# Two-layer GNN kernel: summing partial aggregates before the PSUM-to-row matmuls, with merged weight tiles, re-laid staging buffers and fewer bank-opening matmuls

A Trainium2 kernel in raw Bass, reviewed for correctness before it was run.

## The reference

~~~python
import numpy as np
import jax
import jax.numpy as jnp
def _softmax(x, axis=-1):
    return jax.nn.softmax(x, axis=axis)
def _gelu(x):
    return jax.nn.gelu(x, approximate=True)
def _silu(x):
    return jax.nn.silu(x)
def _sigmoid(x):
    return jax.nn.sigmoid(x)
def _layernorm(x, axis=-1, eps=1e-05):
    m = jnp.mean(x, axis=axis, keepdims=True)
    v = jnp.var(x, axis=axis, keepdims=True)
    return (x - m) / jnp.sqrt(v + eps)
def _scatter_add(tgt, idx, src, axis=0):
    return tgt.at[idx].add(src)
def _segment_sum(src, seg, n):
    return jax.ops.segment_sum(src, seg, n)
kernel_name = 'mk_adj_preln_d2_adj_r2_d24bcc'
def setup_inputs(seed: int=0):
    np.random.seed(seed)
    _w = jnp.asarray
    def _rec_inputs():
        import jax
        import jax.numpy as jnp
        _gk = jax.random.key(seed)
        x = -0.000929 + 1 * jax.random.normal(jax.random.fold_in(_gk, 1), (8192, 64), jnp.float32)
        _a = jax.random.bernoulli(jax.random.fold_in(_gk, 2), 0.000976562, (8192, 8192))
        _a = jnp.logical_or(_a, jnp.eye(8192, dtype=bool))
        _af = _a.astype(jnp.float32)
        _af = _af * jax.random.uniform(jax.random.fold_in(_gk, 3), (8192, 8192), jnp.float32, 0.05, 1)
        adj = _af
        return (x, adj)
    x, adj = _rec_inputs()
    def _L0_gnn_setup():
        import jax, jax.numpy as jnp
        import numpy as np
        P_DROP = 0.1
        key = jax.random.key(seed)
        k1, k2, k3 = jax.random.split(key, 3)
        N, D = (8192, 64)
        x = jax.random.normal(k1, (N, D), dtype=jnp.float32)
        adj = jax.random.uniform(k2, (N, N), dtype=jnp.float32)
        u = jax.random.uniform(k3, (N, D), dtype=jnp.float32)
        return {'x': x, 'adj': adj, 'u': u}
    _L0_gnn_all = _L0_gnn_setup()
    _L0_gnn_in = {k: v for k, v in _L0_gnn_all.items() if k in ('u',)}
    del _L0_gnn_all
    def _L1_gnn_setup():
        import jax, jax.numpy as jnp
        import numpy as np
        HOP = 2
        N = 8192
        HIDDEN = 64
        key = jax.random.key(seed)
        k1, k2, k3 = jax.random.split(key, 3)
        user_embs = jax.random.normal(k1, (N, HIDDEN), dtype=jnp.float32)
        adj = jax.random.uniform(k2, (N, N), dtype=jnp.float32)
        limit = float(np.sqrt(6.0 / (2 * HIDDEN + HIDDEN)))
        W = jax.random.uniform(k3, (HOP, 2 * HIDDEN, HIDDEN), dtype=jnp.float32, minval=-limit, maxval=limit)
        return {'user_embs': user_embs, 'adj': adj, 'W': W}
    _L1_gnn_all = _L1_gnn_setup()
    _L1_gnn_in = {k: v for k, v in _L1_gnn_all.items() if k in ('W',)}
    del _L1_gnn_all
    return {'x': x, 'adj': adj, 'L0_gnn_u': _L0_gnn_in['u'], 'L1_gnn_W': _L1_gnn_in['W']}
def reference(x, adj, L0_gnn_u, L1_gnn_W):
    import jax
    import jax.numpy as jnp
    def _L0_gnn_ref(x, adj, u):
        import jax, jax.numpy as jnp
        import numpy as np
        P_DROP = 0.1
        keep = (u >= P_DROP).astype(x.dtype)
        x_drop = x * keep / (1.0 - P_DROP)
        return jnp.matmul(adj, x_drop)
    def _L1_gnn_ref(user_embs, adj, W):
        import jax, jax.numpy as jnp
        import numpy as np
        HOP = 2
        N = 8192
        HIDDEN = 64
        x = user_embs
        for k in range(HOP):
            agg = adj @ x
            x = jnp.tanh(jnp.concatenate([agg, x], axis=1) @ W[k])
        return x
    h = jnp.maximum(_layernorm(x, axis=-1), 0.0)
    x = x + _L0_gnn_ref(h, adj, L0_gnn_u)
    h = jnp.maximum(_layernorm(x, axis=-1), 0.0)
    x = x + _L1_gnn_ref(h, adj, L1_gnn_W)
    return x
_drawn_inputs = setup_inputs
def setup_inputs(seed=0):
    import zlib
    import numpy as np
    out = dict(_drawn_inputs(seed))
    spreads = {}
    factors = {}
    for name, (base, spread) in spreads.items():
        noise = np.random.default_rng([zlib.crc32(name.encode()), seed]).standard_normal(out[name].shape)
        drawn = base * np.exp(spread * noise) if base else spread * noise
        out[name] = jnp.asarray(drawn.astype(out[name].dtype))
    for name, factor in factors.items():
        out[name] = (out[name] * factor).astype(out[name].dtype)
    return out
~~~

## The kernel before

This version passed the check below.

~~~python
from contextlib import ExitStack
import numpy as np
import concourse.bass as bass
from concourse import mybir
N, D = 8192, 64
P = 128
BLK = 512
NB = N // BLK
Q = BLK // P
KT = N // P
SLOTS = 8
USES = NB // SLOTS
ITEMS = SLOTS // 2
SETS = range(1, NB // ITEMS)
SHORT = range(1, ITEMS + 1)
PIECES = [1, 3, 4, 4, 4]
EPS = 1e-5
P_DROP = 0.1
F32 = mybir.dt.float32
BF16 = mybir.dt.bfloat16
ALU = mybir.AluOpType
ACT = mybir.ActivationFunctionType
AX = mybir.AxisListType
def rows_in(a):
    return ITEMS if a < SETS[-1] else ITEMS - 1
def fours_before(a):
    return sum(rows_in(c) * (c + 1) for c in SETS if c < a)
def short_row(t):
    place = sum(2 * r - 2 if r > 2 else r for r in SHORT if r < t)
    number = sum(r - 2 for r in SHORT if 2 < r < t)
    for s in range(t):
        yield False, s, 0, place, None
        place += 1
        if s < t - 2:
            yield True, s, 0, place, number
            place += 1
            number += 1
SHORT_BLOCKS = 1 + max(x[3] for t in SHORT for x in short_row(t))
SHORT_UNDER = 1 + max(x[4] for t in SHORT for x in short_row(t) if x[0])
def long_row(a):
    for q in range(a + 1):
        for k in range(ITEMS):
            place = SHORT_BLOCKS + SLOTS * (fours_before(a) + q) + 2 * k
            yield False, ITEMS * q + k, max(0, k - ITEMS * (a - q)), place, None
            yield (True, ITEMS * q + k, max(0, k + 2 - ITEMS * (a - q)), place + 1,
                   SHORT_UNDER + ITEMS * (fours_before(a) + q) + k)
B_BLOCKS = SHORT_BLOCKS + SLOTS * fours_before(SETS[-1] + 1)
B_UNDER = SHORT_UNDER + ITEMS * fours_before(SETS[-1] + 1)
def diag_buffer(t):
    return 2 + t if t < 2 else t % 2
def gnn_program(nc, adj, x, u, w, eye, out):
    with ExitStack() as ctx:
        def sb(name, shape, dt=F32):
            return ctx.enter_context(nc.sbuf_tensor(name, shape, dt))
        def bank(name, shape):
            return ctx.enter_context(nc.psum_tensor(name, shape, F32))
        def sem(name):
            return ctx.enter_context(nc.semaphore(name))
        ring = sb("ring", [P, SLOTS, Q * BLK])
        diag = sb("diag", [P, 4, Q * BLK])
        H = sb("H", [P, KT, 2 * D])
        X = sb("X", [P, KT, D])
        part = sb("part", [P, NB + 1, BLK])
        per = BLK // D
        U_ = part[:, 0:KT // per, :].rearrange("p i (t d) -> p (i t) d", d=D)
        scratch = part[:, KT // per:KT // per + 2, :].rearrange("p i (t d) -> p (i t) d", d=D)
        cat2 = sb("cat2", [P, 2, BLK])
        cat, fus = cat2[:, 0, :], cat2[:, 1, :]
        hT = sb("hT", [D, 2, BLK])
        hs = sb("hs", [P, Q, D])
        h2s = sb("h2s", [P, Q, D])
        xs = sb("xs", [P, Q, D])
        xc = sb("xc", [P, Q, D])
        col = sb("col", [P, Q, D])
        ident = sb("ident", [P, P])
        eye2 = sb("eye2", [P, D])
        wa = sb("wa", [P, 2, D])
        wb = sb("wb", [D, 2, D])
        zeros = sb("zeros", [P, BLK], BF16)
        epsb = sb("epsb", [P, 1])
        st = sb("st", [P, 8, KT])
        psU = bank("psU", [P, BLK])
        psF = bank("psF", [P, BLK])
        psV = bank("psV", [P, BLK])
        psD1 = bank("psD1", [P, BLK])
        psD3 = bank("psD3", [P, BLK])
        psT = bank("psT", [D, BLK])
        psZ = bank("psZ", [P, Q * D])
        slot_full = [sem(f"slot_full{k}") for k in range(SLOTS)]
        slot_free = [sem(f"slot_free{k}") for k in range(SLOTS)]
        diag_first = [sem(f"diag_first{t}") for t in range(ITEMS)]
        diag_full, consts = sem("diag_full"), sem("consts")
        x_in = [sem(f"x_in{k}") for k in range(len(PIECES))]
        u_in = [sem(f"u_in{k}") for k in range(len(PIECES))]
        h0_ready, pre_var, pre_std = sem("h0_ready"), sem("pre_var"), sem("pre_std")
        zero_ready = sem("zero_ready")
        dchain, settled = sem("dchain"), sem("settled")
        a_done, a_u_out, a_f_out, a_part, a_xp = [sem(n) for n in ("a_done", "a_u_out", "a_f_out", "a_part", "a_xp")]
        a_var, a_std, a_x1, a_h1 = sem("a_var"), sem("a_std"), sem("a_x1"), sem("a_h1")
        b_hs, b_d1, b_T, b_hT, b_catlo, b_done, b_up, b_cat, b_fout = [sem(n) for n in (
            "b_hs", "b_d1", "b_T", "b_hT", "b_catlo", "b_done", "b_up", "b_cat", "b_fout")]
        b_z, b_h2s, b_h2, b_d3, b_d3out = [sem(n) for n in ("b_z", "b_h2s", "b_h2", "b_d3", "b_d3out")]
        b_col, b_under, b_added = sem("b_col"), sem("b_under"), sem("b_added")
        e_hs, e_T, e_hT, e_mm, e_cat, e_z, e_th, e_o, e_out = [sem(n) for n in (
            "e_hs", "e_T", "e_hT", "e_mm", "e_cat", "e_z", "e_th", "e_o", "e_out")]
        block = ctx.enter_context(nc.Block())
        def settle(eng):
            eng.sem_inc(settled, 1)
        def slot(s):
            return ring[:, s % SLOTS, :]
        def among(eng, b, a, least, then, otherwise):
            if least == 0:
                then()
            elif least >= rows_in(a):
                otherwise()
            else:
                with eng.If(b > least - 1):
                    then()
                with eng.Else():
                    otherwise()
        def slot_use(place, a=None, b=None):
            use = USES * NB + place // SLOTS
            return place % SLOTS, use if a is None else use + (a + 1) * b
        def number_of(number, a=None, b=None):
            return number if a is None else number + ITEMS * (a + 1) * b
        @block.sync
        def _(sp):
            last = 0
            for k, blocks in enumerate(PIECES):
                lo, hi = Q * last, Q * (last + blocks)
                sp.dma_start(X[:, lo:hi, :], x[:, lo * D:hi * D]).then_inc(x_in[k], 16)
                sp.dma_start(U_[:, lo:hi, :], u[:, lo * D:hi * D]).then_inc(u_in[k], 16)
                for s in range(last, min(last + blocks, SLOTS)):
                    sp.dma_start(slot(s), adj[s]).then_inc(slot_full[s], 16)
                last += blocks
            for s in range(SLOTS, NB):
                sp.wait_ge(slot_free[s % SLOTS], s // SLOTS)
                sp.dma_start(slot(s), adj[s]).then_inc(slot_full[s % SLOTS], 16)
            with sp.Fori(1, NB) as i:
                for s in range(NB):
                    sp.wait_ge(slot_free[s % SLOTS], USES * i + s // SLOTS)
                    sp.dma_start(slot(s), adj[i * NB + s]).then_inc(slot_full[s % SLOTS], 16)
            def load(k, use, block):
                sp.wait_ge(slot_free[k], use)
                settle(sp)
                sp.dma_start(ring[:, k, :], block()).then_inc(slot_full[k], 16)
            def skip(k, use):
                sp.wait_ge(slot_free[k], use)
                sp.sem_inc(slot_full[k], 16)
            sp.dma_start(diag[:, diag_buffer(0), :], adj[NB * NB - 1]).then_inc(diag_first[0], 16)
            for t in SHORT:
                for is_under, s, _, place, _ in short_row(t):
                    m, use = slot_use(place)
                    block_at = NB * (NB - 1 - s) + NB + 1 - t if is_under else NB * (NB - 1 - t) + NB - 1 - s
                    sp.wait_ge(slot_free[m], use)
                    sp.dma_start(ring[:, m, :], adj[block_at]).then_inc(slot_full[m], 16)
                if t >= ITEMS:
                    sp.wait_ge(b_d3, t)
                sp.dma_start(diag[:, diag_buffer(t), :], adj[(NB + 1) * (NB - 1 - t)]).then_inc(
                    diag_first[t] if t < ITEMS else diag_full, 16)
            for a in SETS:
                with sp.Fori(0, rows_in(a)) as b:
                    for is_under, s, least, place, _ in long_row(a):
                        m, use = slot_use(place, a, b)
                        among(sp, b, a, least,
                              lambda: load(m, use, lambda: adj[
                                  NB * (NB - 1 - s) + NB - ITEMS * a - b if is_under else
                                  NB * NB - 1 - s - NB * (ITEMS * a + 1) - NB * b]),
                              lambda: skip(m, use))
                    sp.wait_ge(b_d3, ITEMS * a + 1 + b)
                    settle(sp)
                    where = NB * NB - 1 - (NB + 1) * (ITEMS * a + 1) - (NB + 1) * b
                    with sp.If(b % 2 == 0):
                        sp.dma_start(diag[:, 1, :], adj[where]).then_inc(diag_full, 16)
                    with sp.Else():
                        sp.dma_start(diag[:, 0, :], adj[where]).then_inc(diag_full, 16)
            def load_tail(r, j, c, row):
                m, use = slot_use(B_BLOCKS + 2 * r + j)
                load(m, use + c, lambda: adj[NB * row + 1 - j])
            for j in range(2):
                load_tail(0, j, 0, NB - 1)
            with sp.Fori(0, 3) as c:
                for k in range(1, 1 + ITEMS):
                    for j in range(2):
                        load_tail(k, j, c, NB - 1 - k - ITEMS * c)
            for j in range(2):
                load_tail(13, j, 0, 2)
            m, use = slot_use(B_BLOCKS + 28)
            sp.wait_ge(slot_free[m], use)
            sp.dma_start(ring[:, m, :], adj[NB]).then_inc(slot_full[m], 16)
        @block.tensor
        def _(pe):
            def open_bank(ps):
                nc.tensor.matmul(ps[:, :], zeros[:, 0:P], zeros[:, :], start=True, stop=False, skip_group_check=True)
            def one(ps, moving, h, start=False):
                for q in range(Q):
                    lo = D * (q % 2)
                    m = nc.tensor.matmul(ps[lo:lo + D, :], h(q), moving[:, q * BLK:(q + 1) * BLK],
                                         start=start and q < 2, stop=q >= Q - 2, skip_group_check=True)
                return m
            def two(ps, moving, h):
                for q in range(Q):
                    m = nc.tensor.matmul(ps[:, :], h(q), moving[:, q * BLK:(q + 1) * BLK],
                                         start=False, stop=q == Q - 1, skip_group_check=True)
                return m
            def left(j):
                return lambda q: H[:, Q * j + q, 0:D]
            def both(j):
                return lambda q: H[:, Q * j + q, :]
            def first_layer_rows():
                for q in range(Q):
                    c = slice(q * P, (q + 1) * P)
                    nc.tensor.matmul(psZ[:, q * D:(q + 1) * D], cat[:, c], eye2[:, :], start=True, stop=False)
                    m = nc.tensor.matmul(psZ[:, q * D:(q + 1) * D], fus[0:D, c], eye2[0:D, :], start=False, stop=True)
                m.then_inc(a_xp, 1)
            def transposes(src):
                for q in range(Q):
                    m = nc.tensor.transpose(psT[:, q * P:(q + 1) * P], src[:, q, :], ident[:, :])
                return m
            def weights(hop, cat=cat, hT=hT[:, 0, :]):
                for q in range(Q):
                    c = slice(q * P, (q + 1) * P)
                    nc.tensor.matmul(psZ[:, q * D:(q + 1) * D], cat[:, c], wa[:, hop, :], start=True, stop=False)
                    m = nc.tensor.matmul(psZ[:, q * D:(q + 1) * D], hT[:, c], wb[:, hop, :], start=False, stop=True)
                return m
            pe.wait_ge(zero_ready, 1)
            def row_a(i, first):
                if not first:
                    pe.wait_ge(a_u_out, i)
                    pe.wait_ge(a_f_out, i)
                open_bank(psU)
                open_bank(psF)
                for s in range(NB):
                    if first:
                        pe.wait_ge(h0_ready, 1 + sum(s >= sum(PIECES[:k + 1]) for k in range(len(PIECES))))
                        pe.wait_ge(slot_full[s % SLOTS], 16 * (s // SLOTS + 1))
                        m = one(psU, slot(s), left(s))
                        m.then_inc(slot_free[s % SLOTS], 1)
                        continue
                    if s == 0:
                        first_layer_rows()
                    pe.wait_ge(slot_full[s % SLOTS], 16 * (USES * i + s // SLOTS + 1))
                    with pe.If(i < s + 1):
                        one(psU, slot(s), left(s)).then_inc(slot_free[s % SLOTS], 1)
                    with pe.Else():
                        pe.wait_ge(a_h1, s + 1)
                        two(psF, slot(s), both(s)).then_inc(slot_free[s % SLOTS], 1)
                nc.tensor.matmul(psU[:, 0:1], zeros[:, 0:P], zeros[:, 0:1], start=False, stop=True,
                                 skip_group_check=True).then_inc(a_done, 1)
            row_a(0, True)
            pe.wait_ge(consts, 16 * 6)
            with pe.Fori(1, NB) as i:
                row_a(i, False)
            pe.wait_ge(a_u_out, NB)
            pe.wait_ge(a_f_out, NB)
            first_layer_rows()
            fixed = lambda h: lambda q: h[:, q, :]
            def row_b(t, a=None, b=None):
                pe.wait_ge(b_fout, t + 1)
                open_bank(psF)
                pe.wait_ge(b_hs, t + 1)
                settle(pe)
                transposes(hs).then_inc(b_T, 1)
                rows = long_row(a) if a else short_row(t) if t else ()
                seen = False
                for is_under, s, least, place, number in rows:
                    m, use = slot_use(place, a, b)
                    full = 16 * use + 16
                    def right():
                        pe.wait_ge(slot_full[m], full)
                        pe.wait_ge(b_h2, s + 2)
                        two(psF, ring[:, m, :], both(NB - 1 - s)).then_inc(slot_free[m], 1)
                    def below():
                        if not seen:
                            pe.wait_ge(b_col, t - 2)
                        pe.wait_ge(slot_full[m], full)
                        pe.wait_ge(b_added, nth + 1)
                        ps = (psU, psV)[number % 2]
                        one(ps, ring[:, m, :], fixed(col), start=True).then_inc(slot_free[m], 1)
                        nc.tensor.matmul(ps[:, 0:1], zeros[:, 0:P], zeros[:, 0:1], start=False, stop=True,
                                         skip_group_check=True).then_inc(b_under, 1)
                    def none_below():
                        pe.wait_ge(b_added, nth + 2)
                        pe.sem_inc(b_under, 1)
                        pass_slot()
                    def pass_slot():
                        pe.wait_ge(slot_full[m], full)
                        pe.sem_inc(slot_free[m], 1)
                    if is_under:
                        nth = number_of(number, a, b)
                        among(pe, b, a, least, below, none_below)
                        seen = seen or least == 0
                    else:
                        among(pe, b, a, least, right, pass_slot)
                nc.tensor.matmul(psF[:, 0:1], zeros[:, 0:P], zeros[:, 0:1], start=False, stop=True,
                                 skip_group_check=True).then_inc(b_done, 1)
                if a is None and t < ITEMS:
                    pe.wait_ge(diag_first[t], 16)
                else:
                    pe.wait_ge(diag_full, 16 * (t - ITEMS) + 16)
                if a is None:
                    one(psD1, diag[:, diag_buffer(t), :], fixed(hs), start=True).then_inc(b_d1, 1)
                    if t == 0:
                        pe.sem_inc(b_d3, 1)
                    else:
                        pe.wait_ge(b_d3out, t)
                        pe.wait_ge(b_h2, t + 1)
                        one(psD3, diag[:, diag_buffer(t - 1), :], fixed(h2s), start=True).then_inc(b_d3, 1)
                else:
                    for last, (ps, h, there) in enumerate(((psD1, hs, b_d1), (psD3, h2s, b_d3))):
                        if last:
                            pe.wait_ge(b_d3out, t)
                            pe.wait_ge(b_h2, t + 1)
                        with pe.If(b % 2 == 0):
                            one(ps, diag[:, 1 - last, :], fixed(h), start=True).then_inc(there, 1)
                        with pe.Else():
                            one(ps, diag[:, last, :], fixed(h), start=True).then_inc(there, 1)
                pe.wait_ge(b_cat, t + 1)
                pe.wait_ge(b_catlo, t + 1)
                pe.wait_ge(b_hT, t + 1)
                weights(0).then_inc(b_z, 1)
            for t in (0, *SHORT):
                row_b(t)
            for a in SETS:
                with pe.Fori(0, rows_in(a)) as b:
                    row_b(b + ITEMS * a + 1, a, b)
            def row_tail(r, k, c):
                ps = (psU, psV)[k % 2]
                for j in range(2):
                    m, use = slot_use(B_BLOCKS + 2 * k + j)
                    pe.wait_ge(slot_full[m], 16 * (use + c) + 16)
                    if j == 0:
                        pe.wait_ge(e_cat, r + 1)
                    else:
                        pe.wait_ge(b_h2, NB + 1)
                    for q in range(Q):
                        lo = D * (q % 2)
                        x = nc.tensor.matmul(ps[lo:lo + D, :], left(1 - j)(q), ring[:, m, q * BLK:(q + 1) * BLK],
                                             start=j == 0 and q < 2, stop=j == 1 and q >= 2, skip_group_check=True)
                    x.then_inc(slot_free[m], 1)
                nc.tensor.matmul(ps[:, 0:1], zeros[:, 0:P], zeros[:, 0:1], start=False, stop=True,
                                 skip_group_check=True).then_inc(e_mm, 1)
            def turn_tail(r):
                pe.wait_ge(e_hT, r + 1)
                pe.wait_ge(e_hs, r + 1)
                settle(pe)
                transposes(hs).then_inc(e_T, 1)
            def out_tail(r, k):
                pe.wait_ge(e_cat, r + 3)
                pe.wait_ge(e_hT, r + 2)
                pe.wait_ge(e_th, r + 1)
                settle(pe)
                weights(1, cat2[:, k % 2, :], hT[:, k % 2, :]).then_inc(e_z, 1)
            pe.sem_inc(e_T, 1)
            row_tail(0, 0, 0)
            turn_tail(0)
            pe.wait_ge(b_d3out, NB)
            one(psD3, diag[:, (NB - 1) % 2, :], fixed(h2s), start=True).then_inc(b_d3, 1)
            with pe.Fori(0, 3) as c:
                for k in range(1, 1 + ITEMS):
                    r = ITEMS * c + k
                    row_tail(r, k, c)
                    turn_tail(r)
                    out_tail(r - 1, k - 1)
            row_tail(13, 1, 3)
            turn_tail(13)
            out_tail(12, 0)
            m, use = slot_use(B_BLOCKS + 2 * 14)
            pe.wait_ge(slot_full[m], 16 * use + 16)
            pe.wait_ge(e_cat, 14 + 1)
            one(psU, ring[:, m, :], left(0), start=True).then_inc(slot_free[m], 1)
            nc.tensor.matmul(psU[:, 0:1], zeros[:, 0:P], zeros[:, 0:1], start=False, stop=True,
                             skip_group_check=True).then_inc(e_mm, 1)
            turn_tail(14)
            out_tail(13, 1)
            turn_tail(15)
            out_tail(14, 0)
            out_tail(15, 1)
        @block.scalar
        def _(act):
            act.dma_start(ident[:, :], eye).then_inc(consts, 16)
            act.dma_start(eye2[0:D, :], eye[0:D, 0:D]).then_inc(consts, 16)
            act.dma_start(eye2[D:P, :], eye[0:D, 0:D]).then_inc(consts, 16)
            act.dma_start(wa[0:D, :, :], w[:, 0:D, :].rearrange("k r c -> r k c")).then_inc(consts, 16)
            act.dma_start(wa[D:P, :, :], w[:, 0:D, :].rearrange("k r c -> r k c")).then_inc(consts, 16)
            act.dma_start(wb[:, :, :], w[:, D:2 * D, :].rearrange("k r c -> r k c")).then_inc(consts, 16)
            last = 0
            for k, blocks in enumerate(PIECES):
                lo, hi = Q * last, Q * (last + blocks)
                last += blocks
                act.wait_ge(pre_var, k + 1)
                nc.scalar.activation(st[:, 2, lo:hi], st[:, 1, lo:hi],
                                     ACT.Sqrt, bias=epsb[:, 0:1], scale=1.0 / D).then_inc(pre_std, 1)
            with act.Fori(0, NB) as i:
                act.wait_ge(a_done, i + 1)
                nc.scalar.activation(cat[:, :], psU[:, :], ACT.Copy).then_inc(a_u_out, 1)
                act.wait_ge(a_var, i + 1)
                nc.scalar.activation(st[:, 2, 0:Q], st[:, 1, 0:Q], ACT.Sqrt, bias=epsb[:, 0:1],
                                     scale=1.0 / D).then_inc(a_std, 1)
            act.wait_ge(a_xp, NB)
            def row_b(t):
                act.wait_ge(b_T, t + 1)
                nc.scalar.activation(hT[:, 0, :], psT[:, :], ACT.Copy).then_inc(b_hT, 1)
                act.wait_ge(b_d1, t + 1)
                nc.scalar.activation(cat[0:D, :], psD1[0:D, :], ACT.Copy).then_inc(b_catlo, 1)
                act.wait_ge(b_h2, t + 1)
                act.wait_ge(b_d3, t + 1)
                act.wait_ge(b_z, t + 1)
                nc.scalar.activation(h2s[:, :, :], psZ[:, :].rearrange("p (q d) -> p q d", d=D),
                                     ACT.Tanh).then_inc(b_h2s, 1)
            with act.Fori(0, NB) as t:
                row_b(t)
            def turn_tail(r, k):
                act.wait_ge(e_T, r + 2)
                nc.scalar.activation(hT[:, k % 2, :], psT[:, :], ACT.Copy).then_inc(e_hT, 1)
            def out_tail(r):
                act.wait_ge(e_o, r + 1)
                act.wait_ge(e_z, r + 1)
                nc.scalar.activation(xs[:, :, :], psZ[:, :].rearrange("p (q d) -> p q d", d=D),
                                     ACT.Tanh).then_inc(e_th, 1)
            act.sem_inc(e_hT, 1)
            act.sem_inc(e_th, 1)
            turn_tail(0, 0)
            with act.Fori(0, 7) as c:
                for k in range(1, 3):
                    r = 2 * c + k
                    turn_tail(r, k)
                    out_tail(r - 1)
            turn_tail(15, 1)
            out_tail(14)
            out_tail(15)
        @block.vector
        def _(dve):
            count = [0]
            def link(ins, base=0):
                count[0] += 1
                ins.then_inc(dchain, 1)
                dve.wait_ge(dchain, base + count[0])
            def norm(xin, xc, sq_, n, k0, base, var_sem, var_value, std_sem, h_out):
                sum_, var, std, r, e, m = (st[:, j, k0:k0 + n] for j in range(6))
                wide = lambda a: a.unsqueeze(2).broadcast_to((P, n, D))
                link(nc.vector.tensor_reduce(sum_, xin, AX.X, ALU.add), base)
                link(nc.vector.tensor_scalar(m, sum_, 1.0 / D, None, ALU.mult), base)
                link(nc.vector.tensor_tensor(xc, xin, wide(m), ALU.subtract), base)
                link(nc.vector.tensor_tensor(sq_, xc, xc, ALU.mult), base)
                nc.vector.tensor_reduce(var, sq_, AX.X, ALU.add).then_inc(var_sem, 1)
                dve.wait_ge(std_sem, var_value)
                link(nc.vector.reciprocal(r, std), base)
                link(nc.vector.tensor_scalar(m, var, 1.0 / D, EPS, ALU.mult, ALU.add), base)
                link(nc.vector.tensor_tensor(e, r, r, ALU.mult), base)
                link(nc.vector.tensor_tensor(e, e, m, ALU.mult), base)
                link(nc.vector.tensor_scalar(e, e, -0.5, 1.5, ALU.mult, ALU.add), base)
                link(nc.vector.tensor_tensor(r, r, e, ALU.mult), base)
                return nc.vector.scalar_tensor_tensor(h_out, xc, 0.0, wide(r), ALU.max, ALU.mult)
            nc.vector.memset(zeros[:, :], 0.0).then_inc(zero_ready, 1)
            link(nc.vector.memset(epsb[:, :], EPS))
            link(nc.vector.memset(st[:, :, :], 0.0))
            last = 0
            for k, blocks in enumerate(PIECES):
                lo, hi = Q * last, Q * (last + blocks)
                last += blocks
                h0, s3 = H[:, lo:hi, 0:D], scratch[:, 0:hi - lo, :]
                dve.wait_ge(x_in[k], 16)
                link(norm(X[:, lo:hi, :], h0, s3, hi - lo, lo, 0, pre_var, k + 1, pre_std, h0))
                dve.wait_ge(u_in[k], 16)
                link(nc.vector.tensor_scalar(s3, U_[:, lo:hi, :], float(np.float32(P_DROP)),
                                             float(np.float32(1.0) / np.float32(1.0 - P_DROP)), ALU.is_ge, ALU.mult))
                nc.vector.tensor_tensor(h0, h0, s3, ALU.mult).then_inc(h0_ready, 1)
            dve.wait_ge(h0_ready, len(PIECES))
            base0 = count[0]
            per_row = 12
            with dve.Fori(0, NB) as i:
                count[0] = 0
                base = base0 + per_row * i
                dve.wait_ge(a_done, i + 1)
                dve.wait_ge(a_part, i + 1)
                nc.vector.tensor_copy(fus, psF[:, :]).then_inc(a_f_out, 1)
                dve.wait_ge(a_xp, i + 1)
                rows = X[:, bass.ds(Q * i, Q), :]
                link(nc.vector.tensor_tensor(xs[:, :, :], psZ[:, :].rearrange("p (q d) -> p q d", d=D), rows, ALU.add), base)
                link(norm(xs[:, :, :], xc[:, :, :], h2s[:, :, :], Q, 0, base, a_var, i + 1, a_std,
                          H[:, bass.ds(Q * i, Q), D:2 * D]), base)
                settle(dve)
                nc.vector.tensor_copy(rows, xs[:, :, :]).then_inc(a_h1, 1)
                assert count[0] == per_row
            base0 += per_row * NB
            dve.wait_ge(a_h1, NB)
            dve.wait_ge(a_part, NB + 1)
            dve.sem_inc(b_fout, 1)
            dve.sem_inc(b_h2, 1)
            dve.sem_inc(b_added, 2)
            high = cat[D:P, :].unsqueeze(1)
            def end_row_b(t, first=False):
                own = bass.ds(NB - 1 - t, 1)
                dve.wait_ge(b_done, t + 1)
                settle(dve)
                nc.vector.tensor_tensor(high, psF[D:P, :].unsqueeze(1), part[D:P, own, :], ALU.add).then_inc(b_up, 1)
                nc.vector.tensor_copy(part[0:D, own, :], psF[0:D, :].unsqueeze(1)).then_inc(b_fout, 1)
                dve.wait_ge(b_up, t + 1)
                dve.wait_ge(b_d1, t + 1)
                nc.vector.tensor_tensor(high, psD1[D:P, :].unsqueeze(1), high, ALU.add).then_inc(b_cat, 1)
                if first:
                    dve.sem_inc(b_d3out, 1)
                else:
                    dve.wait_ge(b_d3, t + 1)
                    dve.wait_ge(b_fout, t + 1)
                    settle(dve)
                    before = bass.ds(NB - t, 1)
                    lo = part[0:D, before, :]
                    nc.vector.tensor_tensor(lo, psD3[0:D, :].unsqueeze(1), lo, ALU.add)
                    nc.vector.tensor_copy(part[D:P, before, :], psD3[D:P, :].unsqueeze(1)).then_inc(b_d3out, 1)
                dve.wait_ge(b_h2s, t + 1)
                settle(dve)
                nc.vector.tensor_copy(H[:, bass.ds(Q * (NB - 1) - Q * t, Q), 0:D], h2s[:, :, :]).then_inc(b_h2, 1)
            def sums(t, a=None, b=None):
                for is_under, s, least, _, number in long_row(a) if a else short_row(t):
                    if not is_under:
                        continue
                    nth = number_of(number, a, b)
                    def add():
                        dve.wait_ge(b_under, nth + 1)
                        dve.wait_ge(b_added, nth + 1)
                        nc.vector.tensor_tensor(part[:, NB - 1 - s, :], (psU, psV)[number % 2][:, :],
                                                part[:, NB - 1 - s, :], ALU.add).then_inc(b_added, 1)
                    def no_add():
                        dve.wait_ge(b_under, nth + 1)
                        dve.sem_inc(b_added, 1)
                    among(dve, b, a, least, add, no_add)
            end_row_b(0, True)
            for t in SHORT:
                sums(t)
                end_row_b(t)
            for a in SETS:
                with dve.Fori(0, rows_in(a)) as b:
                    t = b + ITEMS * a + 1
                    sums(t, a, b)
                    end_row_b(t)
            dve.sem_inc(e_cat, 2)
            dve.sem_inc(e_o, 1)
            dve.wait_ge(b_added, 2 + B_UNDER)
            def sum_tail(r, k):
                dve.wait_ge(e_mm, r + 1)
                settle(dve)
                nc.vector.tensor_tensor(cat2[:, k % 2, :].unsqueeze(1), (psU, psV)[k % 2][:, :].unsqueeze(1),
                                        part[:, bass.ds(NB - 1 - r, 1), :], ALU.add).then_inc(e_cat, 1)
            def out_tail(r):
                dve.wait_ge(e_th, r + 2)
                settle(dve)
                rows = X[:, bass.ds(Q * (NB - 1) - Q * r, Q), :]
                nc.vector.tensor_tensor(rows, xs[:, :, :], rows, ALU.add).then_inc(e_o, 1)
            sum_tail(0, 0)
            dve.wait_ge(b_d3, NB + 1)
            nc.vector.tensor_tensor(part[0:D, 0, :], psD3[0:D, :], part[0:D, 0, :], ALU.add)
            nc.vector.tensor_copy(part[D:P, 0, :], psD3[D:P, :]).then_inc(b_d3out, 1)
            with dve.Fori(0, 7) as c:
                for k in range(1, 3):
                    r = 2 * c + k
                    sum_tail(r, k)
                    out_tail(r - 1)
            dve.wait_ge(b_d3out, NB + 1)
            dve.wait_ge(e_z, 14)
            nc.vector.tensor_copy(cat2[:, 1, :], part[:, 0, :]).then_inc(e_cat, 1)
            out_tail(14)
            out_tail(15)
        @block.gpsimd
        def _(pool):
            pool.sem_inc(a_part, 1)
            with pool.Fori(0, NB) as i:
                pool.wait_ge(a_f_out, i + 1)
                settle(pool)
                nc.gpsimd.tensor_copy(part[D:P, bass.ds(i, 1), :], fus[D:P, :].unsqueeze(1)).then_inc(a_part, 1)
            pool.wait_ge(a_part, NB + 1)
            pool.wait_ge(a_h1, NB)
            nc.gpsimd.tensor_copy(hs[:, :, :], H[:, Q * (NB - 1):, D:2 * D]).then_inc(b_hs, 1)
            def row_b(t, seen):
                pool.wait_ge(b_d1, t)
                settle(pool)
                nc.gpsimd.tensor_copy(hs[:, :, :], H[:, bass.ds(Q * (NB - 1) - Q * t, Q), D:2 * D]).then_inc(b_hs, 1)
                if seen is None:
                    return
                if not isinstance(seen, int) or seen > 0:
                    pool.wait_ge(b_under, seen)
                pool.wait_ge(b_h2, t)
                settle(pool)
                nc.gpsimd.tensor_copy(col[:, :, :], H[:, bass.ds(Q * (NB + 1) - Q * t, Q), 0:D]).then_inc(b_col, 1)
            for t in SHORT:
                row_b(t, next((number for is_under, _, _, _, number in short_row(t) if is_under), None))
            for a in SETS:
                with pool.Fori(0, rows_in(a)) as b:
                    row_b(b + ITEMS * a + 1, number_of(SHORT_UNDER + ITEMS * fours_before(a), a, b))
            def h2_of(r):
                nc.gpsimd.tensor_copy(hs[:, :, :], H[:, bass.ds(Q * (NB - 1) - Q * r, Q), 0:D]).then_inc(e_hs, 1)
            def store(r):
                pool.wait_ge(e_o, r + 2)
                settle(pool)
                pool.dma_start(out[NB - 1 - r], X[:, bass.ds(Q * (NB - 1) - Q * r, Q), :]
                               .rearrange("p q d -> p (q d)")).then_inc(e_out, 16)
            pool.wait_ge(b_d1, NB)
            nc.gpsimd.tensor_copy(hs[:, :, :], H[:, Q * (NB - 1):, 0:D]).then_inc(e_hs, 1)
            pool.wait_ge(b_h2, NB + 1)
            with pool.Fori(1, NB) as r:
                pool.wait_ge(e_T, r + 1)
                settle(pool)
                h2_of(r)
                store(r - 1)
            pool.wait_ge(e_o, NB + 1)
            pool.dma_start(out[0], X[:, 0:Q, :].rearrange("p q d -> p (q d)")).then_inc(e_out, 16)
            pool.wait_ge(e_out, 16 * NB)
def kernel(x, adj, L0_gnn_u, L1_gnn_W):
    import concourse.bacc as bacc
    from concourse.bass_utils import run_bass_kernel_spmd
    def tiles(a):
        return np.ascontiguousarray(np.asarray(a).reshape(KT, P, D).transpose(1, 0, 2)).reshape(P, KT * D)
    blocks = np.asarray(adj).reshape(NB, BLK, NB, Q, P).transpose(0, 2, 4, 3, 1)
    arrays = {
        "adj": np.ascontiguousarray(blocks).reshape(NB * NB, P, Q * BLK),
        "x": tiles(x),
        "u": tiles(L0_gnn_u),
        "w": np.ascontiguousarray(L1_gnn_W),
        "eye": np.eye(P, dtype=np.float32),
    }
    nc = bacc.Bacc("TRN2", target_bir_lowering=False, num_devices=1)
    ins = {k: nc.dram_tensor(f"{k}_dram", a.shape, F32, kind="ExternalInput").ap() for k, a in arrays.items()}
    out = nc.dram_tensor("out_dram", (NB, P, Q * D), F32, kind="ExternalOutput").ap()
    gnn_program(nc, ins["adj"], ins["x"], ins["u"], ins["w"], ins["eye"], out)
    r = run_bass_kernel_spmd(nc, [{f"{k}_dram": a for k, a in arrays.items()}], core_ids=[0])
    got = r.results[0]["out_dram"]
    return np.asarray(got).reshape(NB, P, Q, D).transpose(0, 2, 1, 3).reshape(N, D)
~~~

## The change

The change cuts TensorE work by halving the matmuls that turn a transposed aggregate into rows. The partial sums are added on VectorE first, so `first_layer_rows` and `weights` each need one full 128-row contraction per tile, with `cat` holding the transposed features in its low half and the aggregate in its high half against a stacked `ws`. ScalarE moves low-partition partials up into `low` so that VectorE can add operands on the same partitions. The zeroing matmuls on `psF` give way to `start=True` on the first real block, and in phase A that block is issued before the row conversion to fill a wait.

~~~diff
--- before.py
+++ after.py
@@ -64,19 +64,19 @@
         per = BLK // D
         U_ = part[:, 0:KT // per, :].rearrange("p i (t d) -> p (i t) d", d=D)
         scratch = part[:, KT // per:KT // per + 2, :].rearrange("p i (t d) -> p (i t) d", d=D)
         cat2 = sb("cat2", [P, 2, BLK])
-        cat, fus = cat2[:, 0, :], cat2[:, 1, :]
-        hT = sb("hT", [D, 2, BLK])
+        cat = cat2[:, 0, :]
+        fus = sb("fus", [P, BLK])
+        low = sb("low", [P, BLK])
         hs = sb("hs", [P, Q, D])
         h2s = sb("h2s", [P, Q, D])
         xs = sb("xs", [P, Q, D])
         xc = sb("xc", [P, Q, D])
         col = sb("col", [P, Q, D])
         ident = sb("ident", [P, P])
         eye2 = sb("eye2", [P, D])
-        wa = sb("wa", [P, 2, D])
-        wb = sb("wb", [D, 2, D])
+        ws = sb("ws", [P, 2, D])
         zeros = sb("zeros", [P, BLK], BF16)
         epsb = sb("epsb", [P, 1])
         st = sb("st", [P, 8, KT])
         psU = bank("psU", [P, BLK])
@@ -96,14 +96,14 @@
         zero_ready = sem("zero_ready")
         dchain, settled = sem("dchain"), sem("settled")
         a_done, a_u_out, a_f_out, a_part, a_xp = [sem(n) for n in ("a_done", "a_u_out", "a_f_out", "a_part", "a_xp")]
         a_var, a_std, a_x1, a_h1 = sem("a_var"), sem("a_std"), sem("a_x1"), sem("a_h1")
-        b_hs, b_d1, b_T, b_hT, b_catlo, b_done, b_up, b_cat, b_fout = [sem(n) for n in (
-            "b_hs", "b_d1", "b_T", "b_hT", "b_catlo", "b_done", "b_up", "b_cat", "b_fout")]
+        b_hs, b_d1, b_T, b_hT, b_low, b_done, b_up, b_cat, b_fout = [sem(n) for n in (
+            "b_hs", "b_d1", "b_T", "b_hT", "b_low", "b_done", "b_up", "b_cat", "b_fout")]
         b_z, b_h2s, b_h2, b_d3, b_d3out = [sem(n) for n in ("b_z", "b_h2s", "b_h2", "b_d3", "b_d3out")]
         b_col, b_under, b_added = sem("b_col"), sem("b_under"), sem("b_added")
-        e_hs, e_T, e_hT, e_mm, e_cat, e_z, e_th, e_o, e_out = [sem(n) for n in (
-            "e_hs", "e_T", "e_hT", "e_mm", "e_cat", "e_z", "e_th", "e_o", "e_out")]
+        e_hs, e_T, e_hT, e_mm, e_sum, e_low, e_cat, e_z, e_th, e_o, e_out = [sem(n) for n in (
+            "e_hs", "e_T", "e_hT", "e_mm", "e_sum", "e_low", "e_cat", "e_z", "e_th", "e_o", "e_out")]
         block = ctx.enter_context(nc.Block())
         def settle(eng):
             eng.sem_inc(settled, 1)
         def slot(s):
@@ -197,49 +197,58 @@
                     lo = D * (q % 2)
                     m = nc.tensor.matmul(ps[lo:lo + D, :], h(q), moving[:, q * BLK:(q + 1) * BLK],
                                          start=start and q < 2, stop=q >= Q - 2, skip_group_check=True)
                 return m
-            def two(ps, moving, h):
+            def two(ps, moving, h, start=False):
                 for q in range(Q):
                     m = nc.tensor.matmul(ps[:, :], h(q), moving[:, q * BLK:(q + 1) * BLK],
-                                         start=False, stop=q == Q - 1, skip_group_check=True)
+                                         start=start and q == 0, stop=q == Q - 1, skip_group_check=True)
                 return m
             def left(j):
                 return lambda q: H[:, Q * j + q, 0:D]
             def both(j):
                 return lambda q: H[:, Q * j + q, :]
             def first_layer_rows():
                 for q in range(Q):
-                    c = slice(q * P, (q + 1) * P)
-                    nc.tensor.matmul(psZ[:, q * D:(q + 1) * D], cat[:, c], eye2[:, :], start=True, stop=False)
-                    m = nc.tensor.matmul(psZ[:, q * D:(q + 1) * D], fus[0:D, c], eye2[0:D, :], start=False, stop=True)
+                    m = nc.tensor.matmul(psZ[:, q * D:(q + 1) * D], cat[:, q * P:(q + 1) * P], eye2[:, :],
+                                         start=True, stop=True)
                 m.then_inc(a_xp, 1)
             def transposes(src):
                 for q in range(Q):
                     m = nc.tensor.transpose(psT[:, q * P:(q + 1) * P], src[:, q, :], ident[:, :])
                 return m
-            def weights(hop, cat=cat, hT=hT[:, 0, :]):
+            def weights(hop, cat=cat):
                 for q in range(Q):
-                    c = slice(q * P, (q + 1) * P)
-                    nc.tensor.matmul(psZ[:, q * D:(q + 1) * D], cat[:, c], wa[:, hop, :], start=True, stop=False)
-                    m = nc.tensor.matmul(psZ[:, q * D:(q + 1) * D], hT[:, c], wb[:, hop, :], start=False, stop=True)
+                    m = nc.tensor.matmul(psZ[:, q * D:(q + 1) * D], cat[:, q * P:(q + 1) * P], ws[:, hop, :],
+                                         start=True, stop=True)
                 return m
             pe.wait_ge(zero_ready, 1)
             def row_a(i, first):
-                if not first:
-                    pe.wait_ge(a_u_out, i)
+                if first:
+                    open_bank(psU)
+                    open_bank(psF)
+                else:
                     pe.wait_ge(a_f_out, i)
-                open_bank(psU)
-                open_bank(psF)
-                for s in range(NB):
+                    with pe.If(i < 2):
+                        pe.wait_ge(a_u_out, 2 * i)
+                        settle(pe)
+                        first_layer_rows()
+                    pe.wait_ge(slot_full[0], 16 * USES * i + 16)
+                    pe.wait_ge(a_h1, 1)
+                    two(psF, slot(0), both(0), start=True).then_inc(slot_free[0], 1)
+                    with pe.If(i > 1):
+                        pe.wait_ge(a_u_out, 2 * i)
+                        settle(pe)
+                        first_layer_rows()
+                    pe.wait_ge(a_u_out, 2 * i)
+                    open_bank(psU)
+                for s in range(0 if first else 1, NB):
                     if first:
                         pe.wait_ge(h0_ready, 1 + sum(s >= sum(PIECES[:k + 1]) for k in range(len(PIECES))))
                         pe.wait_ge(slot_full[s % SLOTS], 16 * (s // SLOTS + 1))
                         m = one(psU, slot(s), left(s))
                         m.then_inc(slot_free[s % SLOTS], 1)
                         continue
-                    if s == 0:
-                        first_layer_rows()
                     pe.wait_ge(slot_full[s % SLOTS], 16 * (USES * i + s // SLOTS + 1))
                     with pe.If(i < s + 1):
                         one(psU, slot(s), left(s)).then_inc(slot_free[s % SLOTS], 1)
                     with pe.Else():
@@ -247,18 +256,18 @@
                         two(psF, slot(s), both(s)).then_inc(slot_free[s % SLOTS], 1)
                 nc.tensor.matmul(psU[:, 0:1], zeros[:, 0:P], zeros[:, 0:1], start=False, stop=True,
                                  skip_group_check=True).then_inc(a_done, 1)
             row_a(0, True)
-            pe.wait_ge(consts, 16 * 6)
+            pe.wait_ge(consts, 16 * 5)
             with pe.Fori(1, NB) as i:
                 row_a(i, False)
-            pe.wait_ge(a_u_out, NB)
-            pe.wait_ge(a_f_out, NB)
+            pe.wait_ge(a_u_out, 2 * NB)
             first_layer_rows()
             fixed = lambda h: lambda q: h[:, q, :]
             def row_b(t, a=None, b=None):
                 pe.wait_ge(b_fout, t + 1)
-                open_bank(psF)
+                if a is None and t == 0:
+                    open_bank(psF)
                 pe.wait_ge(b_hs, t + 1)
                 settle(pe)
                 transposes(hs).then_inc(b_T, 1)
                 rows = long_row(a) if a else short_row(t) if t else ()
@@ -268,9 +277,9 @@
                     full = 16 * use + 16
                     def right():
                         pe.wait_ge(slot_full[m], full)
                         pe.wait_ge(b_h2, s + 2)
-                        two(psF, ring[:, m, :], both(NB - 1 - s)).then_inc(slot_free[m], 1)
+                        two(psF, ring[:, m, :], both(NB - 1 - s), start=s == 0).then_inc(slot_free[m], 1)
                     def below():
                         if not seen:
                             pe.wait_ge(b_col, t - 2)
                         pe.wait_ge(slot_full[m], full)
@@ -315,9 +324,8 @@
                             one(ps, diag[:, 1 - last, :], fixed(h), start=True).then_inc(there, 1)
                         with pe.Else():
                             one(ps, diag[:, last, :], fixed(h), start=True).then_inc(there, 1)
                 pe.wait_ge(b_cat, t + 1)
-                pe.wait_ge(b_catlo, t + 1)
                 pe.wait_ge(b_hT, t + 1)
                 weights(0).then_inc(b_z, 1)
             for t in (0, *SHORT):
                 row_b(t)
@@ -329,9 +337,9 @@
                 for j in range(2):
                     m, use = slot_use(B_BLOCKS + 2 * k + j)
                     pe.wait_ge(slot_full[m], 16 * (use + c) + 16)
                     if j == 0:
-                        pe.wait_ge(e_cat, r + 1)
+                        pe.wait_ge(e_sum, r + 1)
                     else:
                         pe.wait_ge(b_h2, NB + 1)
                     for q in range(Q):
                         lo = D * (q % 2)
@@ -345,13 +353,13 @@
                 pe.wait_ge(e_hs, r + 1)
                 settle(pe)
                 transposes(hs).then_inc(e_T, 1)
             def out_tail(r, k):
-                pe.wait_ge(e_cat, r + 3)
+                pe.wait_ge(e_cat, r + 1)
                 pe.wait_ge(e_hT, r + 2)
                 pe.wait_ge(e_th, r + 1)
                 settle(pe)
-                weights(1, cat2[:, k % 2, :], hT[:, k % 2, :]).then_inc(e_z, 1)
+                weights(1, cat2[:, k % 2, :]).then_inc(e_z, 1)
             pe.sem_inc(e_T, 1)
             row_tail(0, 0, 0)
             turn_tail(0)
             pe.wait_ge(b_d3out, NB)
@@ -366,9 +374,9 @@
             turn_tail(13)
             out_tail(12, 0)
             m, use = slot_use(B_BLOCKS + 2 * 14)
             pe.wait_ge(slot_full[m], 16 * use + 16)
-            pe.wait_ge(e_cat, 14 + 1)
+            pe.wait_ge(e_sum, 14 + 1)
             one(psU, ring[:, m, :], left(0), start=True).then_inc(slot_free[m], 1)
             nc.tensor.matmul(psU[:, 0:1], zeros[:, 0:P], zeros[:, 0:1], start=False, stop=True,
                              skip_group_check=True).then_inc(e_mm, 1)
             turn_tail(14)
@@ -380,11 +388,10 @@
         def _(act):
             act.dma_start(ident[:, :], eye).then_inc(consts, 16)
             act.dma_start(eye2[0:D, :], eye[0:D, 0:D]).then_inc(consts, 16)
             act.dma_start(eye2[D:P, :], eye[0:D, 0:D]).then_inc(consts, 16)
-            act.dma_start(wa[0:D, :, :], w[:, 0:D, :].rearrange("k r c -> r k c")).then_inc(consts, 16)
-            act.dma_start(wa[D:P, :, :], w[:, 0:D, :].rearrange("k r c -> r k c")).then_inc(consts, 16)
-            act.dma_start(wb[:, :, :], w[:, D:2 * D, :].rearrange("k r c -> r k c")).then_inc(consts, 16)
+            act.dma_start(ws[0:D, :, :], w[:, D:2 * D, :].rearrange("k r c -> r k c")).then_inc(consts, 16)
+            act.dma_start(ws[D:P, :, :], w[:, 0:D, :].rearrange("k r c -> r k c")).then_inc(consts, 16)
             last = 0
             for k, blocks in enumerate(PIECES):
                 lo, hi = Q * last, Q * (last + blocks)
                 last += blocks
@@ -392,18 +399,18 @@
                 nc.scalar.activation(st[:, 2, lo:hi], st[:, 1, lo:hi],
                                      ACT.Sqrt, bias=epsb[:, 0:1], scale=1.0 / D).then_inc(pre_std, 1)
             with act.Fori(0, NB) as i:
                 act.wait_ge(a_done, i + 1)
-                nc.scalar.activation(cat[:, :], psU[:, :], ACT.Copy).then_inc(a_u_out, 1)
+                nc.scalar.activation(cat[D:P, :], psU[D:P, :], ACT.Copy).then_inc(a_u_out, 1)
                 act.wait_ge(a_var, i + 1)
                 nc.scalar.activation(st[:, 2, 0:Q], st[:, 1, 0:Q], ACT.Sqrt, bias=epsb[:, 0:1],
                                      scale=1.0 / D).then_inc(a_std, 1)
             act.wait_ge(a_xp, NB)
             def row_b(t):
                 act.wait_ge(b_T, t + 1)
-                nc.scalar.activation(hT[:, 0, :], psT[:, :], ACT.Copy).then_inc(b_hT, 1)
+                nc.scalar.activation(cat[0:D, :], psT[:, :], ACT.Copy).then_inc(b_hT, 1)
                 act.wait_ge(b_d1, t + 1)
-                nc.scalar.activation(cat[0:D, :], psD1[0:D, :], ACT.Copy).then_inc(b_catlo, 1)
+                nc.scalar.activation(low[D:P, :], psD1[0:D, :], ACT.Copy).then_inc(b_low, 1)
                 act.wait_ge(b_h2, t + 1)
                 act.wait_ge(b_d3, t + 1)
                 act.wait_ge(b_z, t + 1)
                 nc.scalar.activation(h2s[:, :, :], psZ[:, :].rearrange("p (q d) -> p q d", d=D),
@@ -411,22 +418,30 @@
             with act.Fori(0, NB) as t:
                 row_b(t)
             def turn_tail(r, k):
                 act.wait_ge(e_T, r + 2)
-                nc.scalar.activation(hT[:, k % 2, :], psT[:, :], ACT.Copy).then_inc(e_hT, 1)
+                nc.scalar.activation(cat2[0:D, k % 2, :], psT[:, :], ACT.Copy).then_inc(e_hT, 1)
+            def low_tail(r):
+                act.wait_ge(e_sum, r + 3)
+                nc.scalar.activation(low[D:P, :], fus[0:D, :], ACT.Copy).then_inc(e_low, 1)
             def out_tail(r):
                 act.wait_ge(e_o, r + 1)
                 act.wait_ge(e_z, r + 1)
                 nc.scalar.activation(xs[:, :, :], psZ[:, :].rearrange("p (q d) -> p q d", d=D),
                                      ACT.Tanh).then_inc(e_th, 1)
             act.sem_inc(e_hT, 1)
             act.sem_inc(e_th, 1)
+            low_tail(0)
             turn_tail(0, 0)
             with act.Fori(0, 7) as c:
                 for k in range(1, 3):
                     r = 2 * c + k
+                    low_tail(r)
                     turn_tail(r, k)
                     out_tail(r - 1)
+            act.wait_ge(b_d3out, NB + 1)
+            act.wait_ge(e_cat, NB - 1)
+            nc.scalar.activation(low[D:P, :], part[0:D, 0, :], ACT.Copy).then_inc(e_low, 1)
             turn_tail(15, 1)
             out_tail(14)
             out_tail(15)
         @block.vector
@@ -473,9 +488,11 @@
                 count[0] = 0
                 base = base0 + per_row * i
                 dve.wait_ge(a_done, i + 1)
                 dve.wait_ge(a_part, i + 1)
-                nc.vector.tensor_copy(fus, psF[:, :]).then_inc(a_f_out, 1)
+                nc.vector.tensor_copy(fus[:, :], psF[:, :]).then_inc(a_f_out, 1)
+                dve.wait_ge(a_f_out, i + 1)
+                nc.vector.tensor_tensor(cat[0:D, :], psU[0:D, :], fus[0:D, :], ALU.add).then_inc(a_u_out, 1)
                 dve.wait_ge(a_xp, i + 1)
                 rows = X[:, bass.ds(Q * i, Q), :]
                 link(nc.vector.tensor_tensor(xs[:, :, :], psZ[:, :].rearrange("p (q d) -> p q d", d=D), rows, ALU.add), base)
                 link(norm(xs[:, :, :], xc[:, :, :], h2s[:, :, :], Q, 0, base, a_var, i + 1, a_std,
@@ -495,11 +512,14 @@
                 dve.wait_ge(b_done, t + 1)
                 settle(dve)
                 nc.vector.tensor_tensor(high, psF[D:P, :].unsqueeze(1), part[D:P, own, :], ALU.add).then_inc(b_up, 1)
                 nc.vector.tensor_copy(part[0:D, own, :], psF[0:D, :].unsqueeze(1)).then_inc(b_fout, 1)
-                dve.wait_ge(b_up, t + 1)
+                dve.wait_ge(b_up, 2 * t + 1)
                 dve.wait_ge(b_d1, t + 1)
-                nc.vector.tensor_tensor(high, psD1[D:P, :].unsqueeze(1), high, ALU.add).then_inc(b_cat, 1)
+                nc.vector.tensor_tensor(high, psD1[D:P, :].unsqueeze(1), high, ALU.add).then_inc(b_up, 1)
+                dve.wait_ge(b_up, 2 * t + 2)
+                dve.wait_ge(b_low, t + 1)
+                nc.vector.tensor_tensor(high, low[D:P, :].unsqueeze(1), high, ALU.add).then_inc(b_cat, 1)
                 if first:
                     dve.sem_inc(b_d3out, 1)
                 else:
                     dve.wait_ge(b_d3, t + 1)
@@ -534,16 +554,19 @@
                 with dve.Fori(0, rows_in(a)) as b:
                     t = b + ITEMS * a + 1
                     sums(t, a, b)
                     end_row_b(t)
-            dve.sem_inc(e_cat, 2)
+            dve.sem_inc(e_sum, 2)
             dve.sem_inc(e_o, 1)
             dve.wait_ge(b_added, 2 + B_UNDER)
             def sum_tail(r, k):
                 dve.wait_ge(e_mm, r + 1)
                 settle(dve)
-                nc.vector.tensor_tensor(cat2[:, k % 2, :].unsqueeze(1), (psU, psV)[k % 2][:, :].unsqueeze(1),
-                                        part[:, bass.ds(NB - 1 - r, 1), :], ALU.add).then_inc(e_cat, 1)
+                nc.vector.tensor_tensor(fus[:, :].unsqueeze(1), (psU, psV)[k % 2][:, :].unsqueeze(1),
+                                        part[:, bass.ds(NB - 1 - r, 1), :], ALU.add).then_inc(e_sum, 1)
+                dve.wait_ge(e_sum, r + 3)
+                dve.wait_ge(e_low, r + 1)
+                nc.vector.tensor_tensor(cat2[D:P, k % 2, :], fus[D:P, :], low[D:P, :], ALU.add).then_inc(e_cat, 1)
             def out_tail(r):
                 dve.wait_ge(e_th, r + 2)
                 settle(dve)
                 rows = X[:, bass.ds(Q * (NB - 1) - Q * r, Q), :]
@@ -558,9 +581,10 @@
                     sum_tail(r, k)
                     out_tail(r - 1)
             dve.wait_ge(b_d3out, NB + 1)
             dve.wait_ge(e_z, 14)
-            nc.vector.tensor_copy(cat2[:, 1, :], part[:, 0, :]).then_inc(e_cat, 1)
+            dve.wait_ge(e_low, NB)
+            nc.vector.tensor_tensor(cat2[D:P, 1, :], part[D:P, 0, :], low[D:P, :], ALU.add).then_inc(e_cat, 1)
             out_tail(14)
             out_tail(15)
         @block.gpsimd
         def _(pool):
~~~

## The check

The check is the build for the chip, then a run in the instruction-level simulator with its race detector on. The run must end, and the outputs must be finite and agree with the reference within bounds. The ways it can end:

A. it passes
B. a data race: two accesses to the same memory (SBUF, PSUM or DRAM) that nothing orders, a PSUM bank conflict among them
C. a semaphore race: a wait that different increments can meet, or an increment or clear that is not ordered with a wait and can change what the wait sees
D. deadlock or hang: instructions wait on each other for ever, whether the build finds the cycle, the simulator stops, or the run times out
E. NaN or inf turns up in an output or on the way
F. wrong values: finite, but they differ from the reference by more than the check allows
G. a read of memory that was never written or still holds another tile's data, or an access out of bounds
H. the build refuses the kernel: no space, an operand or instruction that the hardware rules do not allow, or a check of the builder such as low-precision accumulation
I. the chip stops the program with an error

## The review, before the run

**Phase A, `psF` and block 0.** For i ≥ 1, block 0 is always a finished row, so `two(psF, slot(0), both(0), start=True)` is unconditional and covers all 128 partitions and 512 columns. `pe.wait_ge(a_f_out, i)` orders it after the copy out. At i=1, `a_h1 >= 1` depends on `a_xp`, so `pe.If(i < 2)` issues `first_layer_rows()` first and there is no cycle. For i ≥ 2, `a_h1 >= 1` already holds. `slot_free[0]` still gets two increments per row (s=0 and s=8), and the wait `16 * USES * i + 16` equals the old formula.

**`a_u_out` now has two producers.** ScalarE writes `cat[D:P]` and VectorE writes `cat[0:D]`. Both wait for `a_done` i+1, which TensorE raises only after its wait for 2i. At each wait at most 2i increments exist, so all are required; the final wait is 2·16. ScalarE and VectorE read `psU` concurrently in separate partition halves. The Trainium skill's PSUM page confines collisions to one bank and quadrant, and the passing kernel already read `psD1` this way.

**`psZ`, `fus`, `cat` in phase A.** `a_u_out` 2i includes VectorE's row i-1 add, which follows its read of `psZ` for row i-2. `fus` is rewritten only after `a_part` and the previous `a_xp`. `cat` is rewritten after `a_done`, which follows `first_layer_rows` in TensorE order.

**Phase B.** `psF` is opened at t=0. Every later row begins with s=0 and `least` 0, in `short_row` and `long_row` alike, so `start=s == 0` always runs first, after `b_fout`. `b_up` rises by two per row, with waits 2t+1 and 2t+2. TensorE no longer waits for the `psD1[0:D]` copy directly, but `b_cat` follows `dve.wait_ge(b_low, t + 1)`. ScalarE reuses `cat[0:D]` and `low` only after the previous `b_z`.

**Tail counts.** `e_sum` starts at 2 and reaches r+3 after row r; `row_tail` waits r+1, so the bank's previous sum (row r-2) is done. `e_cat` starts at 0 and reaches r+1; `out_tail` waits r+1. `e_low` reaches 15 after r=14 and 16 after the extra copy, matching `wait_ge(e_low, NB)`. ScalarE's `e_cat >= NB - 1` protects `low` before that copy, and `b_d3out` reaches 17. `low_tail(r)` needs only the first add of `sum_tail(r)`, and everything ahead of it on ScalarE belongs to earlier rows, so the engines do not block each other.

**Reuse of `cat2`.** ScalarE's `out_tail(r-2)` waits `e_z` before `turn_tail(r)`. VectorE's `out_tail(r-2)` waits `e_th` before `sum_tail(r)`. Both halves are therefore free when rewritten, and both are written before `weights` reads them.

**Least trusted place: `fus` and `low` across tail trips.** VectorE reads `fus[D:P]` in the second add of row r and overwrites `fus` in the first add of row r+1. No wait on `e_cat` lies between; only program order and one intervening add separate them. This is a write after a read on one in-order engine, not a stale read. ScalarE's read of `fus[0:D]` is closed by `e_low`. `low` is overwritten after `e_sum` r+4, whose instruction follows the reader in VectorE order. The old code relied on the same in-order completion: `b_d3out` on the second `psD3` read also releases the first. A detector strict about same-engine write-after-read would object here.

**Operands.** VectorE's SBUF pairs share start partition 64, as the Trainium skill's VectorE page asks. Only single-input ScalarE copies shift partitions, 0 to 64.

**Layout, space, numerics.** `ws[0:D]` holds the feature weights and `ws[D:P]` the aggregate weights, matching `cat`. Five constant DMAs match `16 * 5`. SBUF use falls by about half a KiB per partition. VectorE's `per_row` of 12 is unchanged. Only the fp32 summation order moves. The unwritten `low[0:D]` is never read.

Chances: A 0.79, B 0.10, C 0.03, D 0.02, E 0.005, F 0.02, G 0.01, H 0.02, I 0.005.

Forecast: A

## The result

The version failed with a data race.

~~~text
RaceCondition: Single-core race (core 0)
WRITE(fus) without proper synchronization with prior op READ(fus) which is DVE instruction #532, but this WRITE is only synchronized with DVE instructions through #531.
Prior Instruction I-4063 : DVE TensorTensor wait:S[e_low]>=1 out=[dt.float32@cat2_set+65536:[[1024, 64], [1, 512]]] in=[dt.float32@fus_set+32768:[[512, 64], [1, 512]], dt.float32@low_set+32768:[[512, 64], [1, 512]]] op=AluOpType.add  update:S[e_cat]++1
Current Instruction I-4078 : DVE TensorTensor out=[dt.float32@fus_set:[[512, 128], [1, 512]]] in=[dt.float32@psV_set:[[512, 128], [1, 512]], dt.float32@part_set:R[DVE_tmp_4089][[8704, 128], [1, 512]]] op=AluOpType.add  update:S[e_sum]++1
~~~

## The repair

A later version passed the same check. Against the failing version:

~~~diff
--- before.py
+++ after.py
@@ -559,6 +559,8 @@
             dve.sem_inc(e_o, 1)
             dve.wait_ge(b_added, 2 + B_UNDER)
             def sum_tail(r, k):
+                if not isinstance(r, int):
+                    dve.wait_ge(e_cat, r)
                 dve.wait_ge(e_mm, r + 1)
                 settle(dve)
                 nc.vector.tensor_tensor(fus[:, :].unsqueeze(1), (psU, psV)[k % 2][:, :].unsqueeze(1),
~~~

## Why

**The fault.** In the tail, `fus` is one buffer used by two VectorE adds per row. The first add of `sum_tail(r, k)` writes all 128 partitions: `nc.vector.tensor_tensor(fus[:, :].unsqueeze(1), ...).then_inc(e_sum, 1)`. The second reads the upper half: `nc.vector.tensor_tensor(cat2[D:P, k % 2, :], fus[D:P, :], low[D:P, :], ALU.add).then_inc(e_cat, 1)`. The next row's first add writes `fus` again, and nothing VectorE waits for before it implies that the read has completed.

**The reported pair.** The prior instruction waits `S[e_low]>=1` and writes `cat2` at offset 65536. That offset is 64 partitions of 1024 elements, plane 0. With `dve.wait_ge(e_low, r + 1)` this is the second add of `sum_tail(0, 0)`. The current instruction reads `psV`, so `k` is 1, and its register-held `part` offset places it in the loop. The first trip gives r = 1.

**What VectorE has waited for by then:**
- `dve.wait_ge(e_sum, r + 3)` in row 0 covers the first add of row 0. This fits "only synchronized with DVE instructions through #531", with #532 the second add.
- `dve.wait_ge(b_d3, NB + 1)` needs TensorE's last `psD3` product. Before it TensorE waits `b_d3out` ≥ 16, which phase B supplies alone, and no `e_cat`.
- `dve.wait_ge(e_mm, r + 1)`, with value 2, needs `row_tail(1, 1, 0)`. That waits `e_sum` ≥ 2, the value set by `dve.sem_inc(e_sum, 2)`. TensorE's first wait on `e_cat` is in `out_tail(0, 0)`, later in its order.

The increment of `e_cat` by row 0 therefore reaches VectorE through no wait. The `psD3` add and copy between the two adds do not help, because VectorE waits on their `b_d3out` only after the loop.

The gap recurs at the first add of each later row in the loop. `out_tail(r-1)` waits `e_th` ≥ r+1, which traces back through `e_z` to `e_cat` ≥ r. That covers row r-1's second add, while row r's is number r+1. The run stopped at the first pair, so the later ones rest on the code.

**The repair.** `dve.wait_ge(e_cat, r)` before the first add of row r holds it until r second adds, those of rows 0 to r-1, have completed. Row 1 waits for 1, and row 14 for 14. The guard `if not isinstance(r, int)` leaves out only `sum_tail(0, 0)`, where no earlier tail add has read `fus`. Row 15 does not write `fus`. The wait is on an instruction issued earlier on the same engine and already supplied with its inputs, so it adds no cycle of waits. It is a true ordering of the read before the write. The repair has no other line.

**Not part of the fault.** In phase A the read of `fus[0:D]` increments `a_u_out`. TensorE waits for it before `first_layer_rows()`, and VectorE waits `a_xp` before the next row. ScalarE's read of `fus[0:D]` in the tail is covered by `e_low`. ScalarE overwrites `low` after waiting `e_sum` ≥ r+4, raised by a VectorE instruction later than the reader of `low`. The earlier passing version already covers the first `psD3` read by an increment on the next VectorE instruction in the same way. The later version's pass supports the counts in phases A and B and in the rest of the tail.

**Not settled.** The message does not show whether the missing wait would have changed any value in the simulator.

## On a chip

Probably only the checker objects. By the held-instruction model on the Trainium skill's page "VectorE: DVE Perf Modes", the add that follows each reader (the `psD3` add after row 0, the `out_tail` add in the loop) takes its first SBUF input from partition 0 where the reader's started at partition 64, so it starts only when the reader has finished, and the write to `fus` comes later still. That page calls this a model, and nothing was run on a chip.

## The review in hindsight

The review found the place and described it exactly: "VectorE reads `fus[D:P]` in the second add of row r and overwrites `fus` in the first add of row r+1. No wait on `e_cat` lies between". It named the cause, gave B 0.10, and chose A.

The step that went wrong is "The old code relied on the same in-order completion: `b_d3out` on the second `psD3` read also releases the first." The two cases differ. There TensorE does wait, on an increment attached to a later VectorE instruction. Here VectorE waits on no increment from the reader or from anything after it, so issue order alone remains. The precedent does justify the review's finding on `low`, but not the one on `fus`.

Elsewhere the code does have a wait between such a pair. `link` puts `ins.then_inc(dchain, 1)` and `dve.wait_ge(dchain, base + count[0])` after VectorE steps, so in `norm` a wait follows the subtract that reads `m` before `m` is written again, though the next step's read of `xc` needs that wait as well. Phase A's `fus` was closed through `a_u_out` and `a_xp`. Asking which wait does the same job in the tail would have found none.

A smaller slip: between rows 0 and 1 two tensor instructions intervene, the `psD3` add and copy, and not one.

## What to carry to other kernels

When a change adds a single-buffered staging tile inside a loop, find the wait that orders each trip's last read before the next trip's write, even when one engine does both. The detector in this run did not accept program order on VectorE for a write after a read. An increment on a later instruction of the engine can cover earlier ones only if something on the way to the write waits for it. Once a review has written that no wait lies between two accesses, a precedent should count only if it too has no wait.
